# Embedding bags and one-hot through a two-layer MLP to log-softmax

A Trainium2 kernel in raw Bass, and a series of changes to it. Each change is traced through the code, then its result is given.

The kernel takes 1024 rows as eight tiles of 128. Pool gathers embedding rows by indirect DMA into `got` and `got_cat`, and the Vector engine sums the rows in `got` with those of `hvb_top` and `hvf_top`, and copies `got_cat`, into the two slots of `x_sum`. The Tensor engine transposes each slot, runs both layers with every operand split into a high and a low float32r part, and accumulates in the PSUM tensors `hid` and `logit`. The Scalar engine makes the high parts, the ReLU, the exponentials and the logarithm, while the Vector engine makes the low parts, adds the bias and writes the result into `rows[:, u]`, which Sync stores. Each engine runs its own loop over tile pairs, and counting semaphores such as `x_turned`, `logit_done`, `bank_free` and `stored` order the engines against each other.

## The inputs

The reference program's inputs, by name, type and shape:

~~~text
r_d_onehot: float32 [1024, 7]
r_cat_b_ix: int32 [1024]
r_hvb_ix: int32 [1024, 8]
r_hvf_ix: int32 [1024, 8]
r_hvb_top: float32 [1024, 256]
r_hvf_top: float32 [1024, 256]
L0_rec_cat_embeds: float32 [1250, 128]
L0_rec_hvec_embeds: float32 [6250, 256]
L0_rec_W1: float32 [1024, 647]
L0_rec_b1: float32 [1024]
L0_rec_W2: float32 [1250, 1024]
L0_rec_b2: float32 [1250]
~~~

## The kernel

This version passes the check below.

~~~python
import concourse.bass as bass
from concourse import mybir
from contextlib import ExitStack
F32, F32R, I32, BF16 = mybir.dt.float32, mybir.dt.float32r, mybir.dt.int32, mybir.dt.bfloat16
ALU = mybir.AluOpType
ACT = mybir.ActivationFunctionType
AX = mybir.AxisListType
P = 128
BATCH, NNZ = 1024, 8
SYN, SEM = 128, 256
CAT_V, HVEC_V = 1250, 6250
HIDDEN, OUT = 1024, 1250
NDIR = 7
TILES = BATCH // P
NIX = 2 * NNZ + 1
XK = (SYN + 2 * SEM) // P
HK = HIDDEN // P
NC1 = 512
NCH = 3
CW = 418
OUTP = NCH * CW
TAIL = NDIR + 1
LO_ROW = 64
TAILK = LO_ROW + TAIL
MARK = 8192.0
PADB = -3.0e38
SLOTS = NNZ + 1
def build(nc, ix_d, oneh_d, hvb_top, hvf_top, cat_tab, hvec_tab, w1t, w1tail_d, w2t, b2_d, out):
    with ExitStack() as ctx:
        def sb(name, shape, dt=F32):
            return ctx.enter_context(nc.sbuf_tensor(name, shape, dt))
        def pb(name, shape):
            return ctx.enter_context(nc.psum_tensor(name, shape, F32))
        def sem(name):
            return ctx.enter_context(nc.semaphore(name))
        w1_hi = sb("w1_hi", [P, XK, HIDDEN], F32R)
        w1_lo = sb("w1_lo", [P, XK, HIDDEN], F32R)
        w1_tail = sb("w1_tail", [TAILK, HIDDEN], F32R)
        w2_hi = sb("w2_hi", [P, HK, OUTP], F32R)
        w2_lo = sb("w2_lo", [P, HK, OUTP], F32R)
        b2_all = sb("b2_all", [P, OUTP])
        identity = sb("identity", [P, P])
        rows = sb("rows", [P, 3, OUTP])
        ix_raw = sb("ix_raw", [P, TILES, NIX], I32)
        ix_f = sb("ix_f", [P, TILES, NIX])
        ix_neg = sb("ix_neg", [P, TILES, NIX])
        ix_key = sb("ix_key", [P, TILES, NIX])
        ix_sort = sb("ix_sort", [P, TILES, 2 * NNZ])
        ix_bad = sb("ix_bad", [P, TILES, 2 * NNZ])
        ix_dup = sb("ix_dup", [P, TILES, 2, NNZ])
        ix_all = sb("ix_all", [P, TILES, NIX], I32)
        ix_now = sb("ix_now", [P, 2, NIX], I32)
        w1_tail_raw = sb("w1_tail_raw", [TAILK, HIDDEN])
        got = [sb("got_b", [P, SLOTS * SEM]), sb("got_f", [P, SLOTS * SEM])]
        got_cat = sb("got_cat", [P, SYN])
        x_sum = sb("x_sum", [P, 2, XK * P])
        x_hi = sb("x_hi", [P, XK * P], F32R)
        x_lo = sb("x_lo", [P, XK * P], F32R)
        oneh = sb("oneh", [TAILK, BATCH])
        x_tail = sb("x_tail", [TAILK, 2, P], F32R)
        h_act = sb("h_act", [P, HIDDEN])
        h_hi = sb("h_hi", [P, 2, HIDDEN], F32R)
        h_lo = sb("h_lo", [P, 2, HIDDEN], F32R)
        exps = sb("exps", [P, OUTP], BF16)
        maxes = sb("maxes", [P, 2, NCH])
        neg_max = sb("neg_max", [P, 2])
        exp_sum = sb("exp_sum", [P, 2])
        log_sum = sb("log_sum", [P, 2])
        turned = pb("turned", [P, 2 * NC1])
        hid = pb("hid", [P, HIDDEN])
        logit = pb("logit", [P, NCH, NC1])
        ix_loaded, ix_step = sem("ix_loaded"), sem("ix_step")
        ix_staged = [sem("ix_staged0"), sem("ix_staged1")]
        cat_free = [sem("cat_free0"), sem("cat_free1")]
        oneh_loaded, oneh_clear = sem("oneh_loaded"), sem("oneh_clear")
        row_loaded = [sem(f"row_loaded{i}") for i in range(3)]
        b2_loaded = sem("b2_loaded")
        pads_set, ident_zero, ident_done = sem("pads_set"), sem("ident_zero"), sem("ident_done")
        w_hi_done, w_lo_done = sem("w_hi_done"), sem("w_lo_done")
        tail_w_loaded, tail_w_done = sem("tail_w_loaded"), sem("tail_w_done")
        zeroed = [[sem(f"zeroed_{g}{u}") for u in range(2)] for g in "bf"]
        top_loaded = [sem("top_b_loaded"), sem("top_f_loaded")]
        gathered = [sem("gathered_b"), sem("gathered_f")]
        cat_gathered, cat_copied = sem("cat_gathered"), sem("cat_copied")
        summed = [sem("summed_b"), sem("summed_f")]
        x_turned, x_hi_done, x_lo_done = sem("x_turned"), sem("x_hi_done"), sem("x_lo_done")
        tail_hi_done, tail_lo_done = sem("tail_hi_done"), sem("tail_lo_done")
        hid_done, act_done = sem("hid_done"), sem("act_done")
        h_turned, h_hi_done, h_lo_done = sem("h_turned"), sem("h_hi_done"), sem("h_lo_done")
        logit_done = [sem(f"logit_done{c}") for c in range(NCH)]
        bank_free = [sem(f"bank_free{c}") for c in range(NCH)]
        row_free = [sem("row_free0"), sem("row_free1")]
        max_done, exp_done, log_done = sem("max_done"), sem("exp_done"), sem("log_done")
        result_done = sem("result_done")
        stored = [sem("stored0"), sem("stored1")]
        pieces = [(w1t[k * P:(k + 1) * P, :], HIDDEN, w1_hi[:, k, :], w1_lo[:, k, :]) for k in range(XK)]
        pieces += [(w2t[k * P:(k + 1) * P, :], OUT, w2_hi[:, k, 0:OUT], w2_lo[:, k, 0:OUT]) for k in range(HK)]
        block = ctx.enter_context(nc.Block())
        @block.sync
        def _(sp):
            sp.dma_start(ix_raw[:], ix_d).then_inc(ix_loaded, 16)
            for g, top in enumerate((hvb_top, hvf_top)):
                sp.dma_start(got[g][:, NNZ * SEM:], top[0:P, :]).then_inc(top_loaded[g], 16)
            sp.wait_ge(oneh_clear, 2)
            for at in (0, 32, LO_ROW):
                sp.dma_start(oneh[at:at + TAIL, :], oneh_d).then_inc(oneh_loaded, 16)
                sp.dma_start(w1_tail_raw[at:at + TAIL, :], w1tail_d).then_inc(tail_w_loaded, 16)
            for n, (src, width, _, _) in enumerate(pieces):
                if n >= 3:
                    sp.wait_ge(w_lo_done, n - 2)
                sp.dma_start(rows[:, n % 3, 0:width], src).then_inc(row_loaded[n % 3], 16)
            sp.dma_start(b2_all[:, 0:OUT], b2_d.to_broadcast([P, OUT])).then_inc(b2_loaded, 16)
            def load_tops(t):
                for g, top in enumerate((hvb_top, hvf_top)):
                    sp.wait_ge(summed[g], t)
                    sp.dma_start(got[g][:, NNZ * SEM:], top[bass.ds(t * P, P), :]).then_inc(top_loaded[g], 16)
            def store(t, u):
                sp.wait_ge(result_done, t + 1)
                sp.dma_start(out[bass.ds(t * P, P), :], rows[:, u, 0:OUT]).then_inc(stored[u], 16)
            def free_row(i, u):
                sp.wait_ge(stored[u], 16 * i)
                sp.sem_inc(row_free[u], 1)
            load_tops(1)
            for t in range(2):
                load_tops(t + 2)
                store(t, t)
            with sp.Fori(1, TILES // 2 - 1) as i:
                for u in range(2):
                    free_row(i, u)
                    load_tops(2 * i + u + 2)
                    store(2 * i + u, u)
            for u in range(2):
                free_row(TILES // 2 - 1, u)
                store(TILES - 2 + u, u)
            for u in range(2):
                sp.wait_ge(stored[u], 16 * (TILES // 2))
        @block.gpsimd
        def _(pool):
            pool.memset(oneh[:], 0.0).then_inc(oneh_clear, 1)
            pool.memset(w1_tail_raw[:], 0.0).then_inc(oneh_clear, 1)
            for g in range(2):
                pool.memset(got[g][:, 0:NNZ * SEM], 0.0).then_inc(zeroed[g][0], 1)
            pool.memset(identity[:], 0.0).then_inc(ident_zero, 1)
            pool.wait_ge(ident_zero, 1)
            pool.affine_select(out=identity[:], in_=identity[:], compare_op=ALU.not_equal, fill=1.0, base=0,
                               pattern=[[-1, P]], channel_multiplier=1).then_inc(ident_done, 1)
            last_hvec, last_cat = pool.to_reg(HVEC_V - 1), pool.to_reg(CAT_V - 1)
            def gather(n, u):
                for g in range(2):
                    pool.wait_ge(ix_loaded, 16)
                    pool.wait_ge(ix_staged[u], n)
                    pool.wait_ge(zeroed[g][u], n)
                    for j in range(NNZ):
                        at = g * NNZ + j
                        pool.indirect_dma_start(
                            out=got[g][:, j * SEM:(j + 1) * SEM], out_offset=None, in_=hvec_tab,
                            in_offset=bass.IndirectOffsetOnAxis(ap=ix_now[:, u, at:at + 1], axis=0),
                            bounds_check=last_hvec, oob_is_err=False).then_inc(gathered[g], 16)
                pool.wait_ge(ix_loaded, 16)
                pool.wait_ge(cat_free[u], n)
                pool.indirect_dma_start(
                    out=got_cat[:], out_offset=None, in_=cat_tab,
                    in_offset=bass.IndirectOffsetOnAxis(ap=ix_now[:, u, NIX - 1:NIX], axis=0),
                    bounds_check=last_cat, oob_is_err=False).then_inc(cat_gathered, 16)
            with pool.Fori(1, TILES // 2 + 1) as n:
                for u in range(2):
                    gather(n, u)
        @block.scalar
        def _(act):
            act.wait_ge(oneh_loaded, 48)
            def zero(g, t, u):
                act.wait_ge(summed[g], t)
                act.memzero(got[g][:, 0:NNZ * SEM]).then_inc(zeroed[g][u], 1)
            def tail_hi(t, u):
                act.copy(x_tail[:, u, :], oneh[:, bass.ds(t * P, P)]).then_inc(tail_hi_done, 1)
            def x_high(t):
                act.wait_ge(x_turned, t + 1)
                act.copy(x_hi[:], turned[:, 0:XK * P]).then_inc(x_hi_done, 1)
            def relu(t):
                act.wait_ge(hid_done, t + 1)
                act.activation(h_act[:], hid[:], ACT.Relu).then_inc(act_done, 1)
            def h_high(t, u):
                for half in range(2):
                    act.wait_ge(h_turned, 2 * t + half + 1)
                    act.copy(h_hi[:, u, half * NC1:(half + 1) * NC1],
                             turned[:, half * NC1:(half + 1) * NC1]).then_inc(h_hi_done, 1)
            def softmax_sum(t, u):
                act.wait_ge(max_done, t + 1)
                act.activation(exps[:], rows[:, u, :], ACT.Exp, bias=neg_max[:, u:u + 1],
                               accum_out=exp_sum[:, u:u + 1]).then_inc(exp_done, 1)
                act.wait_ge(exp_done, t + 1)
                act.activation(log_sum[:, u:u + 1], exp_sum[:, u:u + 1], ACT.Ln).then_inc(log_done, 1)
            def split_high(n):
                act.wait_ge(row_loaded[n % 3], 16 * (n // 3 + 1))
                act.copy(pieces[n][2], rows[:, n % 3, 0:pieces[n][1]]).then_inc(w_hi_done, 1)
            tail_hi(0, 0)
            act.wait_ge(tail_w_loaded, 48)
            act.copy(w1_tail[:], w1_tail_raw[:]).then_inc(tail_w_done, 1)
            for n in range(XK + 2):
                split_high(n)
            zero(0, 1, 1)
            for n in range(XK + 2, XK + 5):
                split_high(n)
            x_high(0)
            zero(1, 1, 1)
            relu(0)
            for n in range(XK + 5, XK + HK):
                split_high(n)
            h_high(0, 0)
            zero(0, 2, 0)
            def step(t, u, more):
                if more:
                    zero(1, t + 2, u)
                x_high(t + 1)
                tail_hi(t + 1, 1 - u)
                relu(t + 1)
                if more:
                    zero(0, t + 3, 1 - u)
                h_high(t + 1, 1 - u)
                softmax_sum(t, u)
            with act.Fori(0, TILES // 2 - 1) as i:
                for u in range(2):
                    step(2 * i + u, u, True)
            step(TILES - 2, 0, False)
            softmax_sum(TILES - 1, 1)
        @block.vector
        def _(dve):
            steps = [0]
            def link(ins):
                steps[0] += 1
                ins.then_inc(ix_step, 1)
                dve.wait_ge(ix_step, steps[0])
            HV = 2 * NNZ
            for free in (cat_free[0], *bank_free, *row_free):
                dve.sem_inc(free, 1)
            dve.memset(b2_all[:, OUT:], PADB).then_inc(pads_set, 1)
            dve.memset(w2_hi[:, :, OUT:].bitcast(F32), 0.0).then_inc(pads_set, 1)
            dve.memset(w2_lo[:, :, OUT:].bitcast(F32), 0.0).then_inc(pads_set, 1)
            dve.wait_ge(ix_loaded, 16)
            link(dve.tensor_copy(ix_f[:], ix_raw[:]))
            dve.tensor_scalar(ix_neg[:, :, 0:HV], ix_f[:, :, 0:HV], 0.0, float(HVEC_V), ALU.is_lt, ALU.mult)
            link(dve.tensor_scalar(ix_neg[:, :, HV:], ix_f[:, :, HV:], 0.0, float(CAT_V), ALU.is_lt, ALU.mult))
            link(dve.tensor_tensor(ix_f[:], ix_f[:], ix_neg[:], ALU.add))
            link(dve.tensor_scalar(ix_key[:, :, HV:], ix_f[:, :, HV:], 0.0, float(CAT_V - 1), ALU.max, ALU.min))
            link(dve.tensor_copy(ix_all[:, :, HV:], ix_key[:, :, HV:]))
            link(dve.tensor_scalar(ix_neg[:, :, 0:HV], ix_f[:, :, 0:HV], 1.0, None, ALU.add))
            link(dve.scalar_tensor_tensor(out=ix_key[:, :, 0:HV], in0=ix_f[:, :, 0:HV], scalar=float(HVEC_V - 1),
                                          in1=ix_neg[:, :, 0:HV], op0=ALU.is_le, op1=ALU.mult))
            for t in range(TILES):
                for g in range(2):
                    last = dve.max(ix_sort[:, t, g * NNZ:(g + 1) * NNZ], ix_key[:, t, g * NNZ:(g + 1) * NNZ])
            link(last)
            link(dve.tensor_scalar(ix_bad[:], ix_sort[:], 0.0, MARK, ALU.is_le, ALU.mult))
            sorted4 = ix_sort[:].rearrange("p t (g j) -> p (t g) j", g=2)
            bad4 = ix_bad[:].rearrange("p t (g j) -> p (t g) j", g=2)
            dup4 = ix_dup[:].rearrange("p t g j -> p (t g) j")
            link(dve.tensor_tensor(dup4[:, :, 1:], sorted4[:, :, 1:], sorted4[:, :, :NNZ - 1], ALU.is_equal))
            link(dve.scalar_tensor_tensor(out=bad4[:, :, 1:], in0=dup4[:, :, 1:], scalar=MARK,
                                          in1=bad4[:, :, 1:], op0=ALU.mult, op1=ALU.add))
            link(dve.tensor_scalar(ix_sort[:], ix_sort[:], 0.0, -1.0, ALU.max, ALU.add))
            link(dve.tensor_tensor(ix_all[:, :, 0:HV], ix_sort[:], ix_bad[:], ALU.add))
            def stage(t, u):
                dve.tensor_copy(ix_now[:, u, :], ix_all[:, bass.ds(t, 1), :]
                                .rearrange("p a n -> p (a n)")).then_inc(ix_staged[u], 1)
            def sum_rows(g, t, u):
                dve.wait_ge(gathered[g], 16 * NNZ * (t + 1))
                dve.wait_ge(top_loaded[g], 16 * (t + 1))
                at = SYN + g * SEM
                dve.tensor_reduce(x_sum[:, u, at:at + SEM], got[g][:].rearrange("p (s d) -> p d s", s=SLOTS),
                                  AX.X, ALU.add).then_inc(summed[g], 1)
            def take_cat(t, u):
                dve.wait_ge(cat_gathered, 16 * (t + 1))
                dve.tensor_copy(x_sum[:, u, 0:SYN], got_cat[:]).then_inc(cat_copied, 1)
                dve.wait_ge(cat_copied, t + 1)
                dve.sem_inc(cat_free[1 - u], 1)
            def x_low(t):
                dve.wait_ge(x_hi_done, t + 1)
                dve.tensor_tensor(x_lo[:], turned[:, 0:XK * P], x_hi[:].bitcast(F32),
                                  ALU.subtract).then_inc(x_lo_done, 1)
            def tail_low(t, u):
                dve.wait_ge(tail_hi_done, t + 1)
                dve.tensor_tensor(x_tail[LO_ROW:TAILK, u, :], oneh[LO_ROW:TAILK, bass.ds(t * P, P)],
                                  x_tail[LO_ROW:TAILK, u, :].bitcast(F32), ALU.subtract).then_inc(tail_lo_done, 1)
            def h_low(t, u):
                for half in range(2):
                    cols = slice(half * NC1, (half + 1) * NC1)
                    dve.wait_ge(h_hi_done, 2 * t + half + 1)
                    dve.tensor_tensor(h_lo[:, u, cols], turned[:, cols], h_hi[:, u, cols].bitcast(F32),
                                      ALU.subtract).then_inc(h_lo_done, 1)
            def take_logits(c, now, u):
                dve.wait_ge(logit_done[c], now)
                cols = slice(c * CW, (c + 1) * CW)
                dve.tensor_tensor_reduce(rows[:, u, cols], logit[:, c, 0:CW], b2_all[:, cols], 1.0, -3.4e38,
                                         ALU.add, ALU.max, maxes[:, u, c:c + 1]).then_inc(bank_free[c], 1)
            def row_max(t, u):
                for c in range(NCH):
                    dve.wait_ge(bank_free[c], t + 2)
                dve.tensor_reduce(neg_max[:, u:u + 1], maxes[:, u, :], AX.X, ALU.max,
                                  negate=True).then_inc(max_done, 1)
            def result(t, u):
                dve.wait_ge(log_done, t + 1)
                dve.tensor_scalar(rows[:, u, 0:OUT], rows[:, u, 0:OUT], neg_max[:, u:u + 1], log_sum[:, u:u + 1],
                                  ALU.add, ALU.subtract).then_inc(result_done, 1)
            def split_low(n):
                dve.wait_ge(w_hi_done, n + 1)
                _, width, high, low = pieces[n]
                dve.tensor_tensor(low, rows[:, n % 3, 0:width], high.bitcast(F32), ALU.subtract)\
                   .then_inc(w_lo_done, 1)
            stage(0, 0)
            stage(1, 1)
            dve.wait_ge(pads_set, 3)
            for n in range(XK):
                split_low(n)
            tail_low(0, 0)
            dve.wait_ge(tail_w_done, 1)
            dve.tensor_tensor(w1_tail[32:32 + TAIL, :], w1_tail_raw[32:32 + TAIL, :],
                              w1_tail[32:32 + TAIL, :].bitcast(F32), ALU.subtract).then_inc(tail_w_done, 1)
            sum_rows(0, 0, 0)
            for n in range(XK, XK + 5):
                split_low(n)
            sum_rows(1, 0, 0)
            take_cat(0, 0)
            x_low(0)
            for n in range(XK + 5, XK + HK):
                split_low(n)
            sum_rows(0, 1, 1)
            h_low(0, 0)
            def step(t, u, i, more):
                now = t + 1
                dve.wait_ge(row_free[u], i + 1)
                dve.wait_ge(x_turned, now)
                sum_rows(1, t + 1, 1 - u)
                take_cat(t + 1, 1 - u)
                dve.wait_ge(b2_loaded, 16)
                take_logits(0, now, u)
                x_low(t + 1)
                tail_low(t + 1, 1 - u)
                dve.wait_ge(b2_loaded, 16)
                take_logits(1, now, u)
                if more:
                    stage(t + 2, u)
                    sum_rows(0, t + 2, u)
                h_low(t + 1, 1 - u)
                dve.wait_ge(b2_loaded, 16)
                take_logits(2, now, u)
                row_max(t, u)
                result(t, u)
            with dve.Fori(0, TILES // 2 - 1) as i:
                for u in range(2):
                    step(2 * i + u, u, i, True)
            step(TILES - 2, 0, TILES // 2 - 1, False)
            last = TILES - 1
            dve.wait_ge(row_free[1], TILES // 2)
            for c in range(NCH):
                take_logits(c, last + 1, 1)
            row_max(last, 1)
            result(last, 1)
        @block.tensor
        def _(pe):
            def turn_x(t, u):
                for s in (summed[0], summed[1], cat_copied):
                    pe.wait_ge(s, t + 1)
                for k in range(XK):
                    last = pe.transpose(turned[:, k * P:(k + 1) * P], x_sum[:, u, k * P:(k + 1) * P], identity[:])
                last.then_inc(x_turned, 1)
            def first_layer(t, u):
                pe.wait_ge(x_hi_done, t + 1)
                pe.wait_ge(x_lo_done, t + 1)
                pe.wait_ge(tail_lo_done, t + 1)
                for n in range(HIDDEN // NC1):
                    cols = slice(n * NC1, (n + 1) * NC1)
                    pe.matmul(hid[:, cols], x_tail[:, u, :], w1_tail[:, cols], start=True, stop=False)
                    for k in range(XK):
                        xs = slice(k * P, (k + 1) * P)
                        pe.matmul(hid[:, cols], x_hi[:, xs], w1_hi[:, k, cols], start=False, stop=False)
                        pe.matmul(hid[:, cols], x_hi[:, xs], w1_lo[:, k, cols], start=False, stop=False)
                        last = pe.matmul(hid[:, cols], x_lo[:, xs], w1_hi[:, k, cols],
                                         start=False, stop=k == XK - 1)
                last.then_inc(hid_done, 1)
            def turn_h(t):
                pe.wait_ge(act_done, t + 1)
                for k in range(HK):
                    ins = pe.transpose(turned[:, k * P:(k + 1) * P], h_act[:, k * P:(k + 1) * P], identity[:])
                    if k % (HK // 2) == HK // 2 - 1:
                        ins.then_inc(h_turned, 1)
            def second_layer(c, t, u, k0=0, k1=HK):
                if k0 == 0:
                    pe.wait_ge(bank_free[c], t + 1)
                cols = slice(c * CW, (c + 1) * CW)
                for k in range(k0, k1):
                    if c == 0 and k % (HK // 2) == 0:
                        pe.wait_ge(h_hi_done, 2 * t + 1 + k // (HK // 2))
                        pe.wait_ge(h_lo_done, 2 * t + 1 + k // (HK // 2))
                    ks = slice(k * P, (k + 1) * P)
                    pe.matmul(logit[:, c, 0:CW], h_hi[:, u, ks], w2_hi[:, k, cols], start=k == 0, stop=False)
                    pe.matmul(logit[:, c, 0:CW], h_hi[:, u, ks], w2_lo[:, k, cols], start=False, stop=False)
                    last = pe.matmul(logit[:, c, 0:CW], h_lo[:, u, ks], w2_hi[:, k, cols],
                                     start=False, stop=k == HK - 1)
                if k1 == HK:
                    last.then_inc(logit_done[c], 1)
            pe.wait_ge(ident_done, 1)
            turn_x(0, 0)
            pe.wait_ge(w_lo_done, XK)
            pe.wait_ge(tail_w_done, 2)
            first_layer(0, 0)
            turn_h(0)
            pe.wait_ge(w_lo_done, XK + HK)
            pe.wait_ge(pads_set, 3)
            def step(t, u):
                second_layer(0, t, u)
                turn_x(t + 1, 1 - u)
                second_layer(1, t, u)
                first_layer(t + 1, 1 - u)
                second_layer(2, t, u, 0, HK // 2)
                turn_h(t + 1)
                second_layer(2, t, u, HK // 2, HK)
            with pe.Fori(0, TILES // 2 - 1) as i:
                for u in range(2):
                    step(2 * i + u, u)
            step(TILES - 2, 0)
            for c in range(NCH):
                second_layer(c, TILES - 1, 1)
def kernel(r_d_onehot, r_cat_b_ix, r_hvb_ix, r_hvf_ix, r_hvb_top, r_hvf_top, L0_rec_cat_embeds,
           L0_rec_hvec_embeds, L0_rec_W1, L0_rec_b1, L0_rec_W2, L0_rec_b2):
    import numpy as np
    import concourse.bacc as bacc
    from concourse.bass_utils import run_bass_kernel_spmd as run
    ix = np.concatenate([np.asarray(r_hvb_ix), np.asarray(r_hvf_ix), np.asarray(r_cat_b_ix)[:, None]], axis=1)
    ix = ix.reshape(TILES, P, NIX).transpose(1, 0, 2)
    w1t = np.asarray(L0_rec_W1).T
    embedded = SYN + 2 * SEM
    ins = {
        "ix": ix,
        "oneh": np.concatenate([np.asarray(r_d_onehot).T, np.ones((1, BATCH), np.float32)], axis=0),
        "hvb_top": r_hvb_top,
        "hvf_top": r_hvf_top,
        "cat_tab": L0_rec_cat_embeds,
        "hvec_tab": L0_rec_hvec_embeds,
        "w1t": w1t[:embedded],
        "w1tail": np.concatenate([w1t[embedded:], np.asarray(L0_rec_b1)[None, :]], axis=0),
        "w2t": np.asarray(L0_rec_W2).T,
        "b2": np.asarray(L0_rec_b2)[None, :],
    }
    nc = bacc.Bacc("TRN2", target_bir_lowering=False, num_devices=1)
    arrays, args = {}, []
    for name, a in ins.items():
        a = np.ascontiguousarray(a)
        arrays[name + "_dram"] = a
        args.append(nc.dram_tensor(name + "_dram", a.shape, mybir.dt.from_np(a.dtype), kind="ExternalInput").ap())
    args.append(nc.dram_tensor("out_dram", (BATCH, OUT), F32, kind="ExternalOutput").ap())
    build(nc, *args)
    return run(nc, [arrays], core_ids=[0]).results[0]["out_dram"]
~~~

## The check

Each version is built for the chip and then run in the instruction-level simulator with its race detector on. The run must end, and the outputs must be finite and agree with the reference within bounds. A version can fail by a data race (a PSUM bank conflict among them), a semaphore race, a deadlock, NaN or inf, wrong values, a read of memory that it has not written, or a refusal by the build. The simulator fills memory that was never written with NaN and refuses most reads of bytes that still belong to an earlier tile.

## Change 1, to the kernel above

~~~diff
--- before.py
+++ after.py
@@ -88,8 +88,7 @@
         hid_done, act_done = sem("hid_done"), sem("act_done")
         h_turned, h_hi_done, h_lo_done = sem("h_turned"), sem("h_hi_done"), sem("h_lo_done")
         logit_done = [sem(f"logit_done{c}") for c in range(NCH)]
-        bank_free = [sem(f"bank_free{c}") for c in range(NCH)]
-        row_free = [sem("row_free0"), sem("row_free1")]
+        logit_taken = [sem(f"logit_taken{c}") for c in range(NCH)]
         max_done, exp_done, log_done = sem("max_done"), sem("exp_done"), sem("log_done")
         result_done = sem("result_done")
         stored = [sem("stored0"), sem("stored1")]
@@ -117,21 +116,13 @@
             def store(t, u):
                 sp.wait_ge(result_done, t + 1)
                 sp.dma_start(out[bass.ds(t * P, P), :], rows[:, u, 0:OUT]).then_inc(stored[u], 16)
-            def free_row(i, u):
-                sp.wait_ge(stored[u], 16 * i)
-                sp.sem_inc(row_free[u], 1)
             load_tops(1)
-            for t in range(2):
-                load_tops(t + 2)
-                store(t, t)
-            with sp.Fori(1, TILES // 2 - 1) as i:
+            with sp.Fori(0, TILES // 2 - 1) as i:
                 for u in range(2):
-                    free_row(i, u)
                     load_tops(2 * i + u + 2)
                     store(2 * i + u, u)
-            for u in range(2):
-                free_row(TILES // 2 - 1, u)
-                store(TILES - 2 + u, u)
+            for t in (TILES - 2, TILES - 1):
+                store(t, t % 2)
             for u in range(2):
                 sp.wait_ge(stored[u], 16 * (TILES // 2))
         @block.gpsimd
@@ -231,8 +222,7 @@
                 ins.then_inc(ix_step, 1)
                 dve.wait_ge(ix_step, steps[0])
             HV = 2 * NNZ
-            for free in (cat_free[0], *bank_free, *row_free):
-                dve.sem_inc(free, 1)
+            dve.sem_inc(cat_free[0], 1)
             dve.memset(b2_all[:, OUT:], PADB).then_inc(pads_set, 1)
             dve.memset(w2_hi[:, :, OUT:].bitcast(F32), 0.0).then_inc(pads_set, 1)
             dve.memset(w2_lo[:, :, OUT:].bitcast(F32), 0.0).then_inc(pads_set, 1)
@@ -291,10 +281,10 @@
                 dve.wait_ge(logit_done[c], now)
                 cols = slice(c * CW, (c + 1) * CW)
                 dve.tensor_tensor_reduce(rows[:, u, cols], logit[:, c, 0:CW], b2_all[:, cols], 1.0, -3.4e38,
-                                         ALU.add, ALU.max, maxes[:, u, c:c + 1]).then_inc(bank_free[c], 1)
+                                         ALU.add, ALU.max, maxes[:, u, c:c + 1]).then_inc(logit_taken[c], 1)
             def row_max(t, u):
                 for c in range(NCH):
-                    dve.wait_ge(bank_free[c], t + 2)
+                    dve.wait_ge(logit_taken[c], t + 1)
                 dve.tensor_reduce(neg_max[:, u:u + 1], maxes[:, u, :], AX.X, ALU.max,
                                   negate=True).then_inc(max_done, 1)
             def result(t, u):
@@ -327,7 +317,7 @@
             h_low(0, 0)
             def step(t, u, i, more):
                 now = t + 1
-                dve.wait_ge(row_free[u], i + 1)
+                dve.wait_ge(stored[u], 16 * i)
                 dve.wait_ge(x_turned, now)
                 sum_rows(1, t + 1, 1 - u)
                 take_cat(t + 1, 1 - u)
@@ -350,7 +340,7 @@
                     step(2 * i + u, u, i, True)
             step(TILES - 2, 0, TILES // 2 - 1, False)
             last = TILES - 1
-            dve.wait_ge(row_free[1], TILES // 2)
+            dve.wait_ge(stored[1], 16 * (last // 2))
             for c in range(NCH):
                 take_logits(c, last + 1, 1)
             row_max(last, 1)
@@ -385,7 +375,7 @@
                         ins.then_inc(h_turned, 1)
             def second_layer(c, t, u, k0=0, k1=HK):
                 if k0 == 0:
-                    pe.wait_ge(bank_free[c], t + 1)
+                    pe.wait_ge(logit_taken[c], t)
                 cols = slice(c * CW, (c + 1) * CW)
                 for k in range(k0, k1):
                     if c == 0 and k % (HK // 2) == 0:
~~~

The change replaces `bank_free` with `logit_taken`, counted from zero without initial increments, and removes `row_free`, so that the Vector engine waits on `stored` itself and the Sync loop starts at tile 0. Two things are to be checked: whether `take_logits` has read `logit[:, c]` before `second_layer` restarts that bank, and whether the store from `rows[:, u]` has finished before `take_logits` refills it.

Each `logit[:, c]` is 512 fp32 values, one PSUM bank. `take_logits` adds 1 to `logit_taken[c]` when its read completes, once per tile from a count of zero. `second_layer` restarts the bank with `start=k == 0` after `pe.wait_ge(logit_taken[c], t)`, and t increments mean that tiles 0 to t-1 were read. At t = 0 the bank is unused. The second half of bank 2 skips the wait but only continues its sum. `row_max` asks for t+1, which includes the tile's own reads.

For t = 2i+u, i earlier tiles were stored from `rows[:, u]`, so `dve.wait_ge(stored[u], 16 * i)` covers them all; the last tile's 48 covers tiles 1, 3 and 5. Sync now issues stores 0 to 5 in its loop, then 6 and 7, so each slot ends at 64. A store follows `result_done`, hence the Vector engine's wait for the slot's earlier stores. Store t-2 follows `load_tops(t)`, whose `summed` counts and `result_done` are raised by steps up to t-2, so the wait in step t closes no circle.

Verdict: it passes the check.

Result: the version passed the check.

## Change 2, on top of change 1

~~~diff
--- before.py
+++ after.py
@@ -207,6 +207,7 @@
                 relu(t + 1)
                 if more:
                     zero(0, t + 3, 1 - u)
+                act.wait_ge(logit_done[NCH - 1], t)
                 h_high(t + 1, 1 - u)
                 softmax_sum(t, u)
             with act.Fori(0, TILES // 2 - 1) as i:
@@ -226,6 +227,7 @@
             dve.memset(b2_all[:, OUT:], PADB).then_inc(pads_set, 1)
             dve.memset(w2_hi[:, :, OUT:].bitcast(F32), 0.0).then_inc(pads_set, 1)
             dve.memset(w2_lo[:, :, OUT:].bitcast(F32), 0.0).then_inc(pads_set, 1)
+            dve.memset(x_tail[:].bitcast(F32), 0.0).then_inc(pads_set, 1)
             dve.wait_ge(ix_loaded, 16)
             link(dve.tensor_copy(ix_f[:], ix_raw[:]))
             dve.tensor_scalar(ix_neg[:, :, 0:HV], ix_f[:, :, 0:HV], 0.0, float(HVEC_V), ALU.is_lt, ALU.mult)
@@ -298,7 +300,7 @@
                    .then_inc(w_lo_done, 1)
             stage(0, 0)
             stage(1, 1)
-            dve.wait_ge(pads_set, 3)
+            dve.wait_ge(pads_set, 4)
             for n in range(XK):
                 split_low(n)
             tail_low(0, 0)
@@ -395,7 +397,7 @@
             first_layer(0, 0)
             turn_h(0)
             pe.wait_ge(w_lo_done, XK + HK)
-            pe.wait_ge(pads_set, 3)
+            pe.wait_ge(pads_set, 4)
             def step(t, u):
                 second_layer(0, t, u)
                 turn_x(t + 1, 1 - u)
~~~

The change adds a Scalar-engine wait on `logit_done[NCH - 1]` before `h_high` in `step`, and a Vector-engine memset of `x_tail` that raises the `pads_set` target to 4. Two things are to be checked: whether `logit_done[NCH - 1]` can reach `t` without needing `h_high(t + 1, 1 - u)`, and whether the memset of `x_tail` is ordered before the copy in `tail_hi(0, 0)`.

`h_high(t + 1, 1 - u)` overwrites the `h_hi` slot of tile t-1. `logit_done[NCH - 1]` reaches t when `second_layer` finishes bank 2 of tile t-1. Up to there the Tensor engine needs `x_high(t)`, `relu(t)` and `h_high(t - 1, 1 - u)` from the Scalar engine, all issued in its step t-1 or earlier. The Vector engine's part, through `x_low(t)` and `tail_low(t, u)` in its step t-1, needs nothing later from the Scalar engine either. The new wait closes no circle, and at t = 0 it passes at once.

The new memset writes both slots of `x_tail` from the Vector engine and raises `pads_set`. Only the Vector and Tensor engines wait for `pads_set` at 4. `tail_hi(0, 0)` copies `oneh` into `x_tail[:, 0, :]` on the Scalar engine, after only `act.wait_ge(oneh_loaded, 48)`. That count comes from Sync's DMAs, which wait for Pool through `oneh_clear`; no Vector instruction stands in this chain. The memset and the copy are two unordered writes to slot 0, so zeros can land over the copied tail of tile 0. This is a data race on `x_tail`.

Verdict: it fails with a data race.

Result: the version failed with a data race.

~~~text
RaceCondition: Single-core race (core 0)
WRITE(x_tail) without proper synchronization with prior op WRITE(x_tail) which is DVE instruction #4, but this WRITE is only synchronized with DVE instructions through #0.
Prior Instruction I-366 : DVE Memset out=[dt.float32@x_tail_set:[[256, 72], [1, 256]]] mode=Const constant=0  update:S[pads_set]++1
Current Instruction I-222 : ACT TensorCopy wait:S[oneh_loaded]>=48 out=[dt.float32r@x_tail_set:[[256, 72], [1, 128]]] in=[dt.float32@oneh_set:[[1024, 72], [1, 128]]]  update:S[tail_hi_done]++1
~~~

## Change 3, to the kernel above

~~~diff
--- before.py
+++ after.py
@@ -336,13 +336,13 @@
                 x_low(t + 1)
                 tail_low(t + 1, 1 - u)
                 dve.wait_ge(b2_loaded, 16)
-                take_logits(1, now, u)
+                take_logits(1, t, u)
                 if more:
                     stage(t + 2, u)
                     sum_rows(0, t + 2, u)
                 h_low(t + 1, 1 - u)
                 dve.wait_ge(b2_loaded, 16)
-                take_logits(2, now, u)
+                take_logits(2, t, u)
                 row_max(t, u)
                 result(t, u)
             with dve.Fori(0, TILES // 2 - 1) as i:
@@ -350,9 +350,9 @@
                     step(2 * i + u, u, i, True)
             step(TILES - 2, 0, TILES // 2 - 1, False)
             last = TILES - 1
-            dve.wait_ge(row_free[1], TILES // 2)
+            dve.wait_ge(stored[1], 16 * (last // 2))
             for c in range(NCH):
-                take_logits(c, last + 1, 1)
+                take_logits(c, last, 1)
             row_max(last, 1)
             result(last, 1)
         @block.tensor
~~~

The change passes `t` instead of `now` to `take_logits` for banks 1 and 2, passes `last` for every bank of the last tile, and makes that tile wait on `stored[1]` instead of `row_free[1]`. Two things are to be checked: whether `second_layer` has finished the current tile's sums in `logit` when `take_logits` reads them, and whether `rows[:, 1]` is stored before the last tile overwrites it.

`take_logits` opens with `dve.wait_ge(logit_done[c], now)`, and `second_layer` raises `logit_done[c]` once per tile, on the last of its 24 matmuls, so tile t is complete at t+1. Banks 1 and 2 are now given t. At t = 0 the wait for bank 1 is for zero and holds nothing back. Earlier in that step, `take_logits(0, now, u)` shows bank 0 complete, and `x_low(1)` shows `turn_x(1, 1)` complete through `x_hi_done` and `x_turned`. The Tensor engine issues `second_layer(1, t, u)` after that `turn_x`, so none of its matmuls is ordered before the Vector read of `logit[:, 1, 0:CW]`. The read meets writes to the same bank and quadrants, which the Trainium skill, page "PSUM — Partial Sum Buffer", calls a collision; partial sums can be read too.

For `rows[:, 1]`, the last tile waits for 16 * 3 = 48, which is the stores of tiles 1, 3 and 5, so that reuse is ordered. Its reads under `take_logits(c, last, 1)` are one count short in every bank as well, but bank 1 of tile 0 comes first in Vector program order.

Verdict: it fails with a data race.

Result: the version failed with a data race.

~~~text
PsumBankConflict: PSUM bank conflict (core 0): DVE READ(logit) and the earlier PE WRITE(logit) both use PSUM bank 5, partitions 0-31, and nothing orders them: the earlier instruction is PE instruction #86 and engine DVE is only synchronized with PE instructions through #74. Two engines may not access one 2048-byte PSUM bank within the same 32-partition quadrant at the same time, reads included and whether or not their bytes overlap (here partitions 0-127 on PE and 0-127 on DVE): the bank is one single-ported RAM per partition and the hardware does not arbitrate. On trn2 the NEFF runs to completion and NRT reports TRAINIUM_NC_ERROR_TYPE_PSUM_COLLISION (NRT_EXEC_COMPLETED_WITH_ERR, code 1004), a colliding read can return corrupted data and a colliding Activation or DVE write is mostly dropped; measured for every pairing of a PE write, an Activation read or write and a DVE read or write in one block, clean across quadrants and across banks. Order the two with a semaphore wait, or put them on different banks. (neuron-cc's scheduler fences such pairs, in a pass concourse does not run; Tile serializes the accesses to each PSUM bank.)
[cut]
~~~
